# A change to a kernel

A Trainium2 kernel in raw Bass. Each change is traced through the code before it is run; then its result is given, and at the end why.

## The inputs

From the reference program:

~~~python
kernel_name = 'mk_conv_attn_hybrid_d2_conv_nchw512_r4_4c7895'
~~~

The reference program's inputs, by name, type and shape:

~~~text
x: float32 [4, 128, 16, 16]
L0_conv_wq: float32 [16, 128]
L0_conv_bq: float32 [16]
L0_conv_wk: float32 [16, 128]
L0_conv_bk: float32 [16]
L0_conv_wv: float32 [128, 128]
L0_conv_bv: float32 [128]
L0_conv_gamma: float32 [1]
L1_attn_Wk: float32 [128, 128]
L1_attn_Wq: float32 [128, 128]
L1_attn_Wv: float32 [128, 128]
L1_ffn_gate_w: float32 [8, 128]
L1_ffn_w1: float32 [8, 512, 128]
L1_ffn_b1: float32 [8, 512]
L1_ffn_w2: float32 [8, 128, 512]
L1_ffn_b2: float32 [8, 128]
~~~

## The kernel

This version passes the check below. Parts that the changes do not touch are left out, as marked.

~~~python
import numpy as np
import concourse.bass as bass
from concourse import mybir
from concourse.alu_op_type import AluOpType as ALU
from contextlib import ExitStack
B, C, H, W = 4, 128, 16, 16
TOK = H * W
T = B * TOK
HALF = T // 2
NHALF = T // HALF
C8 = C // 8
QK = 2 * C8
HEADS, DK = 8, 16
E, HID = 8, 512
MT = HID // 128
# ... lines 16 to 24 left out
def hybrid_program(nc, x_in, convw, convb, bv, gamma, attw, gate, w1, w2, b1, b2, consts, out):
# ... lines 26 to 28 left out
    comb_rows_dram = nc.dram_tensor("comb_rows", (NHALF, E, HALF), f32, kind="Internal").ap()
    with ExitStack() as ctx:
        def sb(name, shape, dt=f32):
            return ctx.enter_context(nc.sbuf_tensor(name, shape, dt))
        def sem(name):
            return ctx.enter_context(nc.semaphore(name))
        cst = sb("cst", [128, CONSTS])
        ident, avg, cen = cst[:, ID0:ID0 + 128], cst[:, AVG0:AVG0 + 128], cst[:, CEN0:CEN0 + 128]
        ones_par = cst[:, ONE0:ONE0 + 64].rearrange("p (g c) -> p g c", g=2)
# ... lines 38 to 59 left out
        sq = sb("sq", [128, T])
# ... lines 61 to 66 left out
        S = room[:, 2048:4096].rearrange("p (q w k v) -> p q w k v", q=WQ, w=W4, k=K8)
# ... lines 68 to 80 left out
        comb = sb("comb", [128, NHALF, TILES, E])
# ... lines 82 to 91 left out
        pairs = sb("pairs", [128, 2, 4, TOK])
# ... lines 93 to 103 left out
        PS = ctx.enter_context(nc.psum_tensor("PS", [128, 8, 512], f32))
        x_in_s = [sem(f"x_in{p}") for p in range(NHALF)]
        nv_ready, powers = sem("nv_ready"), sem("powers")
        convb_in, bv_in, czero, tzero = sem("convb_in"), sem("bv_in"), sem("czero"), sem("tzero")
        convw_in, attw_in, cst_in = sem("convw_in"), sem("attw_in"), sem("cst_in")
        w1_in, w2_in = [sem(f"w1_in{e}") for e in range(E)], [sem(f"w2_in{s}") for s in range(2)]
        w1h_ready, w1l_ready = sem("w1h_ready"), sem("w1l_ready")
        gamma_in, share_ready, spin_ready = sem("gamma_in"), sem("share_ready"), sem("spin_ready")
        proj_done, cq_ready, ck_ready = sem("proj_done"), sem("cq_ready"), sem("ck_ready")
        vT_done, vT_ready, energy_done = sem("vT_done"), sem("vT_ready"), sem("energy_done")
        cmax_ready, shifted, exp_ready = sem("cmax_ready"), sem("shifted"), sem("exp_ready")
        csum_ready, crcp_ready, A_ready = sem("csum_ready"), sem("crcp_ready"), sem("A_ready")
        last_A_ready = sem("last_A_ready")
        conv_done, t1_ready = sem("conv_done"), sem("t1_ready")
# ... lines 118 to 124 stand in the diff
        nmT_done, nmT_ready = sem("nmT_done"), sem("nmT_ready")
        score_done, prob_ready, paired, pv_done = sem("score_done"), sem("prob_ready"), sem("paired"), sem("pv_done")
        sums_done = sem("sums_done")
        rcp_ready, att_ready, t2_ready = sem("rcp_ready"), sem("att_ready"), sem("t2_ready")
        logits_done, x2h_ready, x2l_ready = sem("logits_done"), sem("x2h_ready"), sem("x2l_ready")
        gstep, gap_ready, gexp_ready, comb_ready = sem("gstep"), sem("gap_ready"), sem("gexp_ready"), sem("comb_ready")
        onehot_ready, gsum_ready, grcp_ready = sem("onehot_ready"), sem("gsum_ready"), sem("grcp_ready")
        combT_done, combT_ready, comb_out = sem("combT_done"), sem("combT_ready"), sem("comb_out")
        combB_in = [sem(f"combB_in{e}") for e in range(E)]
        w2h_ready, w2l_ready = sem("w2h_ready"), sem("w2l_ready")
        g_high = {name: sem(f"g_high_{name}") for name in ("act", "dve")}
        g_low = sem("g_low")
        up_done, gelu_done, down_done = sem("up_done"), sem("gelu_done"), sem("down_done")
        part_ready, acc_done, out_sent = sem("part_ready"), sem("acc_done"), sem("out_sent")
        block = ctx.enter_context(nc.Block())
        def cols(p):
            return slice(p * HALF, (p + 1) * HALF)
        RAW_BANKS = [((4, 5), (6, 7)), ((2, 3), (4, 5)), ((6, 7), (2, 3)), ((4, 5), (6, 7))]
        SCORE_BANKS = [[(0, 1), (2, 3)], [(0, 1), (4, 5)], [(2, 3), (0, 1)], [(4, 5), (2, 3)]] + 4 * [[(4, 5), (6, 7)]]
        PV_BANK = [6, 0, 4, 4]
        SUM_BANK = [7, 1, 5, 5]
        PAIRED = [True, True, True, False, True, True, True, True]
        NMT_BANK = [((0, 0), (0, TOK)), ((2, 0), (3, 0))]
        VISITS = NHALF * E
        LAGS = [1] * 9 + [2, 3, 4, 2, 3, 4] + [5, 2, 3, 4] * 2 + [5, 2] + [3] * (MT * VISITS - 25)
        STEPS = MT * VISITS
# ... lines 151 to 175 stand in the diff
            p = c.start // HALF
            return tiles[p][g][rows, c.start - p * HALF:c.stop - p * HALF]
        def probs_of(u):
            return (first_probs if u < 2 else shared_probs)[:, u % 2]
        def norm_tiles(n):
# ... lines 181 to 187 stand in the diff
        def weigh_visit(n):
            for k in range(VISITS):
                if n == MT * k + WEIGH_LAG - 2 * (k > E):
                    return k
            return None
        @block.sync
        def _(sp):
            for p in range(NHALF):
                sp.dma_start(x_sb[:, cols(p)], x_in[:, cols(p)]).then_inc(x_in_s[p], 16)
# ... lines 197 to 204 left out
            def comb_everywhere(p, part):
                if part == 0:
                    sp.wait_ge(combT_ready, p + 1)
                    sp.dma_start(comb_rows_dram[p], combT[:, cols(p)]).then_inc(comb_out, 16)
                    sp.wait_ge(comb_out, 16 * (p + 1))
                for e in range(E)[part * E // 2:(part + 1) * E // 2]:
                    if p:
                        sp.wait_ge(part_ready, e + 1)
# ... lines 213 to 216 left out
            for n in range(2):
                half = slice(n * E // 2, (n + 1) * E // 2)
                sp.dma_start(w2_sb[:, half, :], w2[:, half, :]).then_inc(w2_in[n], 16)
            for p in range(NHALF):
                comb_everywhere(p, 0)
                comb_everywhere(p, 1)
            for p in range(NHALF):
                sp.wait_ge(acc_done, E * (p + 1))
                sp.dma_start(out[:, cols(p)], t2[:, cols(p)]).then_inc(out_sent, 16)
            sp.wait_ge(out_sent, 16 * NHALF)
        @block.gpsimd
        def _(pool):
# ... lines 229 to 231 left out
            for p in range(NHALF):
# ... lines 233 to 243 left out
            def low_weights2(e):
                pool.wait_ge(w2h_ready, W2_ORDER.index(e) + 1)
                if e == W2_ORDER[0]:
                    pool.wait_ge(pv_done, 4)
                    pool.wait_ge(sums_done, 4)
                nc.gpsimd.tensor_tensor(w2l[e][:, :], w2_sb[:, e, :], w2h[e][:, :].bitcast(f32), ALU.subtract)\
                    .then_inc(w2l_ready, 1)
            def pair(u, s):
                j = slice(2 * s, 2 * s + 2)
                pool.wait_ge(prob_ready, 2 * u + s + 1)
                if u >= 2:
                    pool.wait_ge(sums_done, u - 1)
                nc.gpsimd.tensor_tensor(pairs[:, u % 2, j, :], probs_of(u)[:, j, 0, :], probs_of(u)[:, j, 1, :],
                                        ALU.add).then_inc(paired, 1)
            def accumulate(k, s, p):
                pool.wait_ge(part_ready, k + 1)
                if not (isinstance(k, int) and k == 0):
                    pool.wait_ge(acc_done, k)
                nc.gpsimd.tensor_tensor(t2[:, cols(p)], t2[:, cols(p)], part[:, s, :], ALU.add).then_inc(acc_done, 1)
            def rstd(n):
                pool.wait_ge(nv_ready, n + 1)
                if n >= 2:
                    pool.wait_ge(spread_done, n - 1)
                k = len(norm_tiles(n))
                nc.gpsimd.tensor_tensor(ny[:, n % 2, 0:k], nv[:, n % 2, 0:k], half_power[:, 0:k], ALU.pow)\
                    .then_inc(rstd_ready, 1)
            def gate_exp(p):
                pool.wait_ge(gap_ready, p + 1)
                nc.gpsimd.tensor_tensor(g_exp[:, :], euler[:, :], g_gap[:, :], ALU.pow).then_inc(gexp_ready, 1)
            pool.wait_ge(powers, 1)
# ... lines 274 to 286 stand in the diff
            rstd(4)
            for n in range(STEPS):
                for p in range(NHALF):
                    if n == GATING[p] + G_EXP:
                        gate_exp(p)
                if n == NORM + 2:
                    rstd(5)
                if n in SCORES:
                    for s in range(2):
                        pair(SCORES[n], s)
# ... lines 297 to 303 left out
        def _(act):
# ... lines 305 to 311 left out
            for p in range(NHALF):
                act.wait_ge(proj_done, p + 1)
                pair = slice(2 * p, 2 * p + 2)
# ... lines 315 to 323 left out
            def norm_square(n):
                c = NORM_COLS[n]
                act.wait_ge(centered, n + 1)
                nc.scalar.activation(sq[:, c], PS[:, CEN_BANK[n], 0:c.stop - c.start], ACT.Square).then_inc(sq_ready, 1)
            def norm_dev(n):
                c = NORM_COLS[n]
                nc.scalar.activation(dev[:, c], PS[:, CEN_BANK[n], 0:c.stop - c.start], ACT.Copy).then_inc(dev_ready, 1)
            def high_weights(e):
                act.wait_ge(w1_in[e], 16)
                nc.scalar.activation(w1h[e][:, :], w1raw[e][:, :], ACT.Copy).then_inc(w1h_ready, 1)
            def high_weights2(e):
                act.wait_ge(w2_in[e // (E // 2)], 16)
                act.wait_ge(w1l_ready, e + 1)
                nc.scalar.activation(w2h[e][:, :], w2_sb[:, e, :], ACT.Copy).then_inc(w2h_ready, 1)
            def high_gelu(n):
                act.wait_ge(gelu_done, n + 1)
                act.wait_ge(down_done, n - GR + 1)
                nc.scalar.activation(Gh[:, n % GR, :], G[:, n % GR, :], ACT.Copy)\
                    .then_inc(g_high["act"], 1)
            def heads_out(n, src, c):
                g = n // 2
                if n % 2 == 0:
                    nc.scalar.activation(part_of(kT, g, slice(None), c), src, ACT.Copy).then_inc(act_kq_ready, 1)
                else:
                    nc.scalar.activation(part_of(qT, g, slice(None), c), src, ACT.Identity, bias=row16).then_inc(act_kq_ready, 1)
            def first_heads(n):
# ... lines 350 to 356 stand in the diff
                act.wait_ge(qkv_done, 8 + n + 1)
                heads_out(n, PS[:, KQ_BANK[n], :], cols(1))
            def values_out(p):
                act.wait_ge(v_done, p + 1)
                act.wait_ge(vzero, 2 * (p + 1))
                dst = vpad[p][:, :, :, :].rearrange("p t h c -> p (t h c)")\
                    .rearrange("p (th r) -> p th r", r=64)
                src = PS[:, V_BANK[p], :].rearrange("p (th r) -> p th r", r=32)
                for par in range(2):
                    nc.scalar.activation(dst[:, :, 48 * par:48 * par + DK], src[:, :, DK * par:DK * (par + 1)], ACT.Copy)\
                        .then_inc(v_ready, 1)
            def exps(u, s):
                banks = SCORE_BANKS[u][s]
                act.wait_ge(score_done, 2 * u + s + 1)
                if u >= 4:
                    act.wait_ge(pv_done, u - 1)
                    act.wait_ge(sums_done, u - 1)
                nc.scalar.activation(probs_of(u)[:, 2 * s:2 * s + 2, :, :].rearrange("p a b c -> p (a b c)"),
                                     PS[:, banks[0]:banks[-1] + 1, :].rearrange("p a b -> p (a b)"), ACT.Exp,
                                     scale=DK ** -0.5).then_inc(prob_ready, 1)
            def gelu(n):
# ... lines 378 to 387 stand in the diff
                act.wait_ge(vT_done, i + 1)
                nc.scalar.activation(vT[:, 4 * i:4 * i + 4, :].rearrange("p a c -> p (a c)"), PS[:, 4 + i, :], ACT.Copy)\
                    .then_inc(vT_ready, 1)
            conv_exp(0)
            conv_exp(1)
            high_weights(0)
# ... lines 394 to 399 left out
            for n in range(2):
                norm_square(n)
            for n in range(2):
                norm_dev(n)
            norm_square(2)
            norm_dev(2)
# ... lines 406 to 416 stand in the diff
            norm_square(3)
            norm_dev(3)
            norm_square(4)
            norm_dev(4)
            other_heads(0)
            load_table(ACT.Gelu)
            other_heads(1)
            for n in range(STEPS):
                if n in SCORES:
                    for s in range(2):
                        exps(SCORES[n], s)
# ... lines 428 to 430 left out
                if n == VALUES_AT:
                    values_out(1)
                if n >= ACT_HIGH:
# ... lines 434 to 436 left out
                if n == NORM:
# ... lines 438 to 440 left out
        def _(dve):
# ... lines 442 to 446 left out
            for p in range(NHALF):
                dve.wait_ge(proj_done, p + 1)
                pair = slice(2 * p, 2 * p + 2)
                nc.vector.tensor_scalar(cq[32:32 + C8, pair, :, :, 1].rearrange("c b w h -> c (b w h)"),
                                        PS[96:96 + C8, p, :], convb_sb[96:96 + C8, 0:1], None, ALU.add).then_inc(cq_ready, 1)
                nc.vector.tensor_scalar(ck[0:C8, pair, :], PS[0:C8, p, 0:TOK].rearrange("c (b n) -> c b n", b=2),
                                        convb_sb[0:C8, 0:1], None, ALU.add).then_inc(ck_ready, 1)
# ... lines 454 to 461 left out
            def sums(q):
                dve.wait_ge(exp_ready, q + 1)
                nc.vector.tensor_reduce(csum[:, q], A[:, q * W4:(q + 1) * W4, :, :], AX.X, ALU.add)\
                    .then_inc(csum_ready, 1)
                dve.wait_ge(csum_ready, q + 1)
                nc.vector.reciprocal(crcp[:, q], csum[:, q]).then_inc(crcp_ready, 1)
# ... lines 468 to 474 left out
            sums(0)
            shift(2)
            sums(1)
            shift(3)
            sums(2)
            sums(3)
# ... lines 481 to 483 left out
            def conv_add(n):
# ... lines 485 to 489 left out
                nc.vector.scalar_tensor_tensor(
                    t1[:, c].rearrange("p (b n) -> p b n", b=k), PS[:, 4 + b:4 + b + k, 0:TOK],
                    gamma_sb[:, 0:1], x_sb[:, c].rearrange("p (b n) -> p b n", b=k),
                    ALU.mult, ALU.add).then_inc(t1_ready, 1)
# ... lines 494 to 498 left out
            def norm_variance(n):
                dve.wait_ge(var_done, n + 1)
                if n >= 2:
                    dve.wait_ge(rstd_ready, n - 1)
                k = len(norm_tiles(n))
                nc.vector.tensor_scalar(nv[:, n % 2, 0:k], PS[:, VAR_BANK[n], 0:k], EPS, None, ALU.add)\
                    .then_inc(nv_ready, 1)
            def norm_out(n):
                dve.wait_ge(dev_ready, n + 1)
                dve.wait_ge(spread_done, n + 1)
                c = NORM_COLS[n]
                nc.vector.tensor_tensor(xn[:, c], dev[:, c], PS[:, VAR_BANK[n], 0:c.stop - c.start],
                                        ALU.mult).then_inc(xn_ready, 1)
            def heads_out(n):
                g = n // 2
                dve.wait_ge(qkv_done, n + 1)
                src, c = PS[:, FIRST_KQ[n], 0:TOK], NORM_COLS[0]
                if n % 2 == 0:
                    nc.vector.tensor_copy(part_of(kT, g, slice(None), c), src).then_inc(dve_kq_ready, 1)
                else:
                    nc.vector.tensor_scalar(part_of(qT, g, slice(None), c), src, row16, None, ALU.add).then_inc(dve_kq_ready, 1)
# ... lines 520 to 531 left out
            def image_max_rows(b):
                tok = slice(b * TOK, (b + 1) * TOK)
                for g in range(2):
                    bank, c = NMT_BANK[b][g]
                    dve.wait_ge(nmT_done, 2 * b + (2 if b == 0 else g + 1))
                    nc.vector.tensor_tensor(part_of(kT, g, slice(None), tok), part_of(kT, g, slice(None), tok), PS[:, bank, c:c + TOK], ALU.add)\
                        .then_inc(nmT_ready, 1)
            def max_rows():
                for g in range(2):
# ... lines 541 to 552 stand in the diff
                nc.vector.reciprocal(att[:, b % 2, :], PS[:, SUM_BANK[b], 0:TOK]).then_inc(rcp_ready, 1)
                dve.wait_ge(rcp_ready, b + 1)
                dve.wait_ge(pv_done, 2 * (b + 1))
                nc.vector.tensor_tensor(att[:, b % 2, :], PS[:, PV_BANK[b], 0:TOK], att[:, b % 2, :], ALU.mult)\
                    .then_inc(att_ready, 1)
                dve.wait_ge(att_ready, b + 1)
                nc.vector.tensor_tensor(t2[:, tok], t1[:, tok], att[:, b % 2, :], ALU.add).then_inc(t2_ready, 1)
            def high_x2(n):
                c = NORM_COLS[n]
                dve.wait_ge(xn_ready, n)
# ... lines 563 to 570 left out
            def top_logits(p):
                dve.wait_ge(logits_done, p + 1)
                for t in range(TILES):
                    last = nc.vector.max(g_top[:, t, :], PS[:, GATE_BANK[p], t * E:(t + 1) * E])
                then(last)
            def top_experts(p):
                for t in range(TILES):
                    last = nc.vector.max_index(g_at[:, t, :], g_top[:, t, :], PS[:, GATE_BANK[p], t * E:(t + 1) * E])
                then(last)
# ... lines 580 to 584 left out
            def top_weights(p):
                dve.wait_ge(gexp_ready, p + 1)
                dve.wait_ge(onehot_ready, 2 * (p + 1))
                nc.vector.tensor_scalar(g_sum[:, :], g_exp[:, :], 1.0, None, ALU.add).then_inc(gsum_ready, 1)
# ... lines 589 to 591 left out
                then(nc.vector.tensor_tensor(g_oh1[:, :, :], g_oh1[:, :, :], g_oh2[:, :, :], ALU.add))
# ... lines 593 to 595 left out
            def comb_rows(p):
                dve.wait_ge(combT_done, p + 1)
                nc.vector.tensor_copy(combT[:, cols(p)], PS[0:E, GATE_BANK[p], :]).then_inc(combT_ready, 1)
            def high_gelu(n):
                dve.wait_ge(gelu_done, n + 1)
                if n == SPLIT0:
                    dve.wait_ge(pv_done, 4)
                    dve.wait_ge(sums_done, 4)
                if n >= SPLIT0 + GR:
                    dve.wait_ge(down_done, n - GR + 1)
                nc.vector.tensor_copy(Gh[:, n % GR, :], G[:, n % GR, :]).then_inc(g_high["dve"], 1)
            def low_gelu(n):
                dve.wait_ge(g_high[high_engine(n)], high_count(n))
                nc.vector.tensor_tensor(Gl[:, n % GR, :], G[:, n % GR, :], Gh[:, n % GR, :].bitcast(f32), ALU.subtract)\
                    .then_inc(g_low, 1)
            def weigh(k):
                dve.wait_ge(down_done, MT * (k + 1))
                dve.wait_ge(combB_in[k % E], 16 * (k // E + 1))
                if k >= 2:
                    dve.wait_ge(acc_done, k - 1)
                nc.vector.scalar_tensor_tensor(part[:, k % 2, :], PS[:, Y_BANK[k % 2], :], b2_sb[:, k % E:k % E + 1],
                                               combB[:, k % E, :], ALU.add, ALU.mult).then_inc(part_ready, 1)
            for n in range(3):
                conv_add(n)
# ... lines 620 to 625 stand in the diff
            dve.wait_ge(vzero, 2)
# ... lines 627 to 633 stand in the diff
            raw_max(2, 1)
# ... lines 635 to 642 stand in the diff
            norm_variance(4)
            for n in range(3, 5):
                norm_out(n)
                high_x2(n)
            for n in range(3, 5):
                low_x2(n)
            for n in range(STEPS):
# ... lines 650 to 655 left out
                if n == NORM + 1:
                    norm_variance(5)
                if n == NORM + 3:
# ... lines 659 to 664 left out
                for p in range(NHALF):
                    g = n - GATING[p]
                    if g == G_LOGITS:
                        top_logits(p)
                    if g == G_ORDER:
                        top_experts(p)
                    if g == G_WEIGHTS:
# ... lines 672 to 680 stand in the diff
            dve.wait_ge(acc_done, VISITS - 1)
            nc.vector.tensor_tensor(t2[:, cols(1)], t2[:, cols(1)], part[:, (VISITS - 1) % 2, :], ALU.add).then_inc(acc_done, 1)
        @block.tensor
        def _(pe):
            mm = nc.tensor.matmul
            def turn(count, bank=6):
                for _ in range(count):
                    mm(PS[:, bank, :], spin[:, 0:128], spin, start=True, stop=True)
# ... lines 689 to 691 left out
            for p in range(NHALF):
                pe.wait_ge(x_in_s[p], 16)
                x2 = x_sb[:, cols(p)].rearrange("c (b g n) -> c g b n", b=2, g=K2N)
                for g in range(K2N):
                    mm(PS[64 + 32 * g:64 + 32 * g + C8, p, :].rearrange("c (b w h) -> c b w h", b=2, w=W),
                       convw_sb[:, 0:C8], x_sb[:, cols(p)].rearrange("c (b h w) -> c b w h", b=2, h=H),
                       start=True, stop=True)
                for g in range(K2N):
                    last = mm(PS[32 * g:32 * g + C8, p, 0:TOK].rearrange("c (b n) -> c b n", b=2), convw_sb[:, C8:QK],
                              x2[:, g], start=True, stop=True)
                last.then_inc(proj_done, 1)
            def energy(q):
                if q == 0:
                    pe.wait_ge(cq_ready, 2 * NHALF)
                    pe.wait_ge(ck_ready, 2 * NHALF)
                for w in range(W4):
                    for b in range(B):
                        last = mm(PS[32 * b:32 * (b + 1), q, w * K8 * W:(w + 1) * K8 * W],
                                  cq[:, b, W4 * q + w, :, :].rearrange("c h k -> c (h k)"), ck[:, b, :],
                                  start=True, stop=True)
                last.then_inc(energy_done, 1)
            x_k = x_sb[:, :].rearrange("c (n k) -> c k n", k=K8)
            def conv_values(i):
                for k in range(4 * i, 4 * i + 4):
                    last = mm(PS[:, 4 + i, (k % 4) * C:(k % 4 + 1) * C], x_k[:, k, :], convw_sb[:, QK:QK + C],
                              start=False, stop=True, skip_group_check=True)
                    if k % 4 == 1:
                        turn(1)
                last.then_inc(vT_done, 1)
            def conv_bias(i):
# ... lines 722 to 724 left out
                mm(PS[:, 4 + i, :].rearrange("p (a c) -> p a c", c=C), share[:, :],
                   bv_sb[:, :].unsqueeze(1).broadcast_to([128, 4, C]), start=True, stop=False, skip_group_check=True)
            def conv_apply(g):
# ... lines 728 to 732 left out
                for k in range(K8):
                    for b in range(B):
                        rows = slice(32 * b, 32 * (b + 1))
                        last = mm(PS[:, 4 + b, g * 128:(g + 1) * 128], vT[rows, k, :],
                                  A[rows, 8 * g:8 * (g + 1), k, :], start=(k == 0), stop=(k == K8 - 1))
                        if g and k == K8 - 1:
                            last.then_inc(conv_done, 1)
            def norm_center(n):
                c = NORM_COLS[n]
                if n < 3:
                    pe.wait_ge(t1_ready, n + 1)
                else:
                    pe.wait_ge(t2_ready, (1, 2, 4)[n - 3])
                mm(PS[:, CEN_BANK[n], 0:c.stop - c.start], cen, (t1 if n < 3 else t2)[:, c], start=True, stop=True)\
# ... lines 747 to 754 stand in the diff
                last.then_inc(var_done, 1)
# ... lines 756 to 779 stand in the diff
                    .then_inc(qkv_done, 1)
            def project_other(n):
                w = 2 * (n % 2) + n // 2
                mm(PS[:, KQ_BANK[n], :], attw_sb[:, w * 128:(w + 1) * 128], xn[:, cols(1)], start=True, stop=True)\
                    .then_inc(qkv_done, 1)
            def project_half(n, i):
                if n == 0 and i == 0:
                    pe.wait_ge(other_xn, 1)
                w, c = 2 * (n % 2) + n // 2, HALF + i * TOK
                last = mm(PS[:, KQ_BANK[n], i * TOK:(i + 1) * TOK], attw_sb[:, w * 128:(w + 1) * 128],
                          xn[:, c:c + TOK], start=True, stop=True)
                if i:
                    last.then_inc(qkv_done, 1)
            def warm(stage, count, n=HID):
                pe.wait_ge(w1h_ready, 1)
# ... lines 795 to 801 stand in the diff
                              attw_sb[:, 512:640], start=True, stop=True)
                last.then_inc(v_done, 1)
            def head_rows(j):
                return slice(32 * j, 32 * j + 32)
            def raw_scores(t):
                b = t // 2
# ... lines 808 to 817 stand in the diff
                    for j in range(4):
                        last = mm(PS[:, RAW_BANKS[t][j // 2][j % 2], g * TOK:(g + 1) * TOK],
                                  part_of(kT, g, head_rows(j), slice(t * 128, (t + 1) * 128)),
                                  part_of(qT, g, head_rows(j), slice(b * TOK, (b + 1) * TOK)), start=True, stop=True)
                        if g and j % 2:
                            last.then_inc(raw_done, 1)
# ... lines 824 to 830 stand in the diff
                for j in range(4):
                    last = mm(PS[:, 4 + j, 0:TOK], part_of(kT, g, head_rows(j), slice(t * 128, (t + 1) * 128)),
                              part_of(qT, g, head_rows(j), slice(b * TOK, (b + 1) * TOK)), start=True, stop=True)
                last.then_inc(raw_done, 1)
            def image_max_transpose(b):
                pe.wait_ge(max_ready, 4 * (b + 1))
                if b:
                    pe.wait_ge(prob_ready, 2)
                else:
                    pe.wait_ge(v_ready, 2)
                for g in range(2):
                    bank, c = NMT_BANK[b][g]
                    for t in range(2):
                        last = nc.tensor.transpose(PS[:, bank, c + t * 128:c + (t + 1) * 128],
                                                   nmx[0][:, g, 2 * b + t, :], ident)
                    last.then_inc(nmT_done, 1)
            def max_transpose():
                pe.wait_ge(max_ready, 4 * TILES)
                for g in range(2):
                    for t in range(TILES):
                        last = nc.tensor.transpose(PS[:, 4 + g, t * 128:(t + 1) * 128], nmx[1][:, g, t, :], ident)
# ... lines 852 to 859 stand in the diff
                if u == 1 and s == 0:
                    pe.wait_ge(prob_ready, 1)
                if u == 1 and s == 1:
                    pe.wait_ge(max_ready, 4 * 2 - 1)
                if u == 2 and s == 0:
                    pe.wait_ge(prob_ready, 3)
                if u == 3 and s == 0:
                    pe.wait_ge(prob_ready, 5)
                tok = slice(b * TOK, (b + 1) * TOK)
                for mt in range(2):
                    m = slice(b * TOK + mt * 128, b * TOK + (mt + 1) * 128)
                    for a, bank in enumerate(SCORE_BANKS[u][s]):
                        rows = head_rows(2 * s + a)
                        last = mm(PS[:, bank, mt * TOK:(mt + 1) * TOK], part_of(qT, g, rows, m), part_of(kT, g, rows, tok),
                                  start=True, stop=True)
                last.then_inc(score_done, 1)
            def scores_of_four(u):
                b, g = u // 2, u % 2
                pe.wait_ge(nmT_ready, 6)
                pe.wait_ge(prob_ready, 2 * u)
                if u == 6:
                    pe.wait_ge(t2_ready, 3)
                tok = slice(b * TOK, (b + 1) * TOK)
                for mt in range(2):
                    m = slice(b * TOK + mt * 128, b * TOK + (mt + 1) * 128)
                    for j in range(4):
                        last = mm(PS[:, 4 + j, mt * TOK:(mt + 1) * TOK], part_of(qT, g, head_rows(j), m),
                                  part_of(kT, g, head_rows(j), tok), start=True, stop=True)
                        if mt and j % 2:
                            last.then_inc(score_done, 1)
            def values(u):
                b, g = u // 2, u % 2
                pe.wait_ge(prob_ready, 2 * u + 2)
# ... lines 893 to 896 left out
                for mt in range(2):
                    for j in range(4):
                        last = mm(PS[head_rows(j), PV_BANK[b], 0:TOK], vpad[b // 2][:, 2 * (b % 2) + mt, 2 * j + g, :],
                                  probs_of(u)[:, j, mt, :], start=(g == 0 and mt == 0), stop=(g == 1 and mt == 1),
                                  skip_group_check=True)
                last.then_inc(pv_done, 1)
# ... lines 903 to 911 stand in the diff
                    pe.wait_ge(prob_ready, 4 * b + 4)
                for mt in range(1 if PAIRED[u] else 2):
                    for j in range(4):
                        addend = pairs[:, u % 2, j, :] if PAIRED[u] else probs_of(u)[:, j, mt, :]
# ... lines 916 to 921 stand in the diff
                    last = mm(PS[:, GATE_BANK[p], t * E:(t + 1) * E], xn[:, p * HALF + t * 128:p * HALF + (t + 1) * 128],
                              gate_sb[:, :], start=True, stop=True)
                last.then_inc(logits_done, 1)
            def comb_rows(p):
                pe.wait_ge(comb_ready, p + 1)
                for t in range(TILES):
                    last = nc.tensor.transpose(PS[0:E, GATE_BANK[p], t * 128:(t + 1) * 128], comb[:, p, t, :], ident)
                last.then_inc(combT_done, 1)
            def up(n):
                e, p, m = n // MT % E, n // (MT * E), n % MT
                if m == 0 and p == 0:
                    pe.wait_ge(w1l_ready, e + 1)
                if n >= 2:
                    pe.wait_ge(gelu_done, n - 1)
                if n % (MT * E) == 0:
                    pe.wait_ge(x2h_ready, p + 2)
                o, ms = PS[:, U_BANK[n % 2], :], slice(m * 128, (m + 1) * 128)
                mm(o, w1h[e][:, ms], x2h[:, cols(p)], start=True, stop=False)
                mm(o, w1l[e][:, ms], x2h[:, cols(p)], start=False, stop=False)
                if n % (MT * E) == 0:
                    pe.wait_ge(x2l_ready, p + 2)
                mm(o, w1h[e][:, ms], x2l[:, cols(p)], start=False, stop=True).then_inc(up_done, 1)
            def down(n):
                k, m = n // MT, n % MT
                e = k % E
                if m == 0:
                    if k in (0, E // 2):
                        pe.wait_ge(w2_in[k // (E // 2)], 16)
                    if k >= 2:
# ... lines 951 to 958 stand in the diff
                if m == 0:
                    pe.wait_ge(w2l_ready, W2_ORDER.index(e) + 1)
# ... lines 961 to 967 stand in the diff
                conv_bias(i)
            for q in range(WQ):
                energy(q)
                turn(1)
            for i in range(2):
                conv_values(i)
# ... lines 974 to 977 left out
            pe.wait_ge(cst_in, 64)
            warm(0, 2)
            norm_center(0)
            norm_center(1)
            norm_var(0)
            norm_center(2)
# ... lines 984 to 1004 stand in the diff
                for s in range(2):
                    scores(u, s)
            image_max_transpose(1)
            values(0)
            scores(2, 0)
            scores(2, 1)
            sums(0)
            scores(3, 0)
            scores(3, 1)
            sums(1)
# ... lines 1015 to 1041 stand in the diff
                    project_v(1)
                for p in range(NHALF):
                    g = n - GATING[p]
                    if g == G_LOGITS:
                        logits(p)
                    if g == G_ROWS:
# ... lines 1048 to 1061 stand in the diff
                down(n)
def kernel(**inputs):
    import concourse.bacc as bacc
    from concourse.bass_utils import run_bass_kernel_spmd
    a = {k: np.asarray(v) for k, v in inputs.items()}
    def by_parity(w):
        w = w.reshape(C, HEADS // 2, 2, DK).transpose(0, 2, 1, 3)
# ... lines 1069 to 1100 left out
~~~

## The check

Each version is built for the chip and then run in the instruction-level simulator with its race detector on. The run must end, and the outputs must be finite and agree with the reference within bounds. A version can fail by a data race, a semaphore race, a deadlock, NaN or inf, wrong values, a read of memory that it has not written, or a refusal by the build. The simulator fills memory that was never written with NaN and refuses most reads of bytes that still belong to an earlier tile.

## Change 1, to the kernel above

~~~diff
--- before.py
+++ after.py
@@ -118,7 +118,7 @@
         table_loaded = sem("table_loaded")
         centered, dev_ready, sq_ready = sem("centered"), sem("dev_ready"), sem("sq_ready")
         var_done, spread_done, rstd_ready, xn_ready = sem("var_done"), sem("spread_done"), sem("rstd_ready"), sem("xn_ready")
-        spread_out, other_xn, unit2_paired = sem("spread_out"), sem("other_xn"), sem("unit2_paired")
+        spread_out, other_xn = sem("spread_out"), sem("other_xn")
         qkv_done, act_kq_ready, dve_kq_ready = sem("qkv_done"), sem("act_kq_ready"), sem("dve_kq_ready")
         v_done, v_ready, vzero = sem("v_done"), sem("v_ready"), sem("vzero")
         raw_done, max_ready = sem("raw_done"), sem("max_ready")
@@ -151,25 +151,30 @@
         WEIGH_LAG = 9
         NORM_COLS = 2 * [slice(0, TOK), slice(TOK, HALF), slice(HALF, T)]
         CEN_BANK = [0, 1, 2, 2, 3, 4]
-        VAR_BANK = [3, 5, 1, 6, 7, 5]
-        FIRST_KQ, SECOND_KQ = (6, 7, 4, 1), ((0, 0), (0, TOK), (1, 0), (1, TOK))
+        VAR_BANK = [3, 5, 4, 6, 7, 5]
+        OTHER_SPREAD_BANK = 2
+        FIRST_KQ, SECOND_KQ = (6, 7, 0, 1), ((0, 0), (0, TOK), (1, 0), (1, TOK))
         KQ_BANK = (4, 5, 6, 7)
-        V_BANK = [0, 4]
+        V_BANK = [0, 2]
         WARM_BANK = [3, 4, 0, 1]
         U_BANK, Y_BANK, GATE_BANK = (0, 1), (2, 3), (3, 4)
         GATING = [0, 32]
         RAW0, RAW_STEPS, NORM = 2, 8, 27
         SCORES, ATTENDS = {11: 4, 15: 5, 19: 6, 23: 7}, {16: 2, 24: 3}
+        LATE_SCORES = (19,)
         HEADS_AT = {0: (2, 3)}
-        VALUES_AT = 1
+        VALUES_AT = 10
         G_LOGITS, G_ORDER, G_EXP, G_WEIGHTS, G_ROWS = 0, 1, 2, 2, 4
         SPLIT0, ACT_HIGH = 3 * MT, 24
+        SPLIT = [n for n in range(SPLIT0, STEPS) if n not in (17, 18)]
         HIGH_W2 = {n: e for n, e in enumerate(W2_ORDER)}
         LOW_W2 = {n + 1: e for n, e in enumerate(W2_ORDER)}
         def high_engine(n):
             return "dve" if n < ACT_HIGH else "act"
         def high_count(n):
-            return sum(high_engine(k) == high_engine(n) for k in range(SPLIT0, n + 1))
+            return sum(high_engine(k) == high_engine(n) for k in SPLIT if k <= n)
+        def split_count(n):
+            return sum(k <= n for k in SPLIT)
         def downs(n):
             return range(max(0, n - LAGS[n - 1]) if n else 0, n + 1 - LAGS[n])
         def part_of(tiles, g, rows, c):
@@ -181,7 +186,7 @@
             cols = NORM_COLS[n]
             return range(cols.start // 128, cols.stop // 128)
         def paired_by(u, s):
-            return 2 * sum(PAIRED[k] and k != 2 for k in range(u)) + s + 1
+            return 2 * sum(PAIRED[:u]) + s + 1
         def raw_slot(n):
             r = n - RAW0
             return (TILES + r // 2, r % 2) if 0 <= r < RAW_STEPS else None
@@ -274,13 +279,13 @@
             rstd(0)
             rstd(1)
             for e in range(E):
-                if e == 4:
+                if e == 1:
                     rstd(2)
-                if e == 5:
+                if e == 7:
                     pool.wait_ge(spread_out, 1)
                     nc.gpsimd.tensor_tensor(xn[:, cols(1)], dev[:, cols(1)], sq[:, cols(1)], ALU.mult).then_inc(other_xn, 1)
                 low_weights(e)
-            for u in range(2):
+            for u in range(3):
                 for s in range(2):
                     pair(u, s)
             rstd(3)
@@ -350,7 +355,7 @@
                 act.wait_ge(qkv_done, n + 1)
                 heads_out(n, PS[:, FIRST_KQ[n], 0:TOK], NORM_COLS[0])
             def second_heads(n):
-                act.wait_ge(qkv_done, 6 if n < 2 else 8)
+                act.wait_ge(qkv_done, 4 + n + 1)
                 bank, c = SECOND_KQ[n]
                 heads_out(n, PS[:, bank, c:c + TOK], NORM_COLS[1])
             def other_heads(n):
@@ -378,10 +383,10 @@
                 c = MT * (n // MT % E) + n % MT
                 act.wait_ge(up_done, n + 1)
                 k = n - GR
-                if 0 <= k < SPLIT0:
+                if k in SPLIT:
+                    act.wait_ge(g_low, split_count(k))
+                elif k >= 0:
                     act.wait_ge(down_done, k + 1)
-                if k >= SPLIT0:
-                    act.wait_ge(g_low, k - SPLIT0 + 1)
                 nc.scalar.activation(G[:, n % GR, :], PS[:, U_BANK[n % 2], :], ACT.Gelu, bias=b1_sb[:, c:c + 1])\
                     .then_inc(gelu_done, 1)
             def conv_values_out(i):
@@ -406,11 +411,12 @@
             act.wait_ge(cst_in, 64)
             for n in range(2):
                 first_heads(n)
-            for n in range(4):
+            second_heads(0)
+            act.wait_ge(spread_done, 3)
+            nc.scalar.activation(sq[:, cols(1)], PS[:, OTHER_SPREAD_BANK, :], ACT.Copy).then_inc(spread_out, 1)
+            for n in range(1, 4):
                 second_heads(n)
             values_out(0)
-            act.wait_ge(spread_done, 3)
-            nc.scalar.activation(sq[:, cols(1)], PS[:, VAR_BANK[2], :], ACT.Copy).then_inc(spread_out, 1)
             for u in range(4):
                 for s in range(2):
                     exps(u, s)
@@ -541,12 +547,6 @@
                     dve.wait_ge(nmT_done, 4 + g + 1)
                     nc.vector.tensor_tensor(part_of(kT, g, slice(None), cols(1)), part_of(kT, g, slice(None), cols(1)), PS[:, 4 + g, :], ALU.add)\
                         .then_inc(nmT_ready, 1)
-            def pair_unit2(s):
-                j = slice(2 * s, 2 * s + 2)
-                dve.wait_ge(prob_ready, 2 * 2 + s + 1)
-                dve.wait_ge(sums_done, 1)
-                nc.vector.tensor_tensor(pairs[:, 0, j, :], probs_of(2)[:, j, 0, :], probs_of(2)[:, j, 1, :], ALU.add)\
-                    .then_inc(unit2_paired, 1)
             def attend(b):
                 tok = slice(b * TOK, (b + 1) * TOK)
                 dve.wait_ge(sums_done, 2 * (b + 1))
@@ -620,6 +620,7 @@
             norm_variance(0)
             norm_variance(1)
             norm_out(0)
+            norm_variance(2)
             norm_out(1)
             for n in range(2, 4):
                 heads_out(n)
@@ -627,7 +628,6 @@
             raw_max(0, 0)
             raw_max(0, 1)
             raw_max(1, 0)
-            norm_variance(2)
             raw_max(1, 1)
             raw_max(2, 0)
             image_max_rows(0)
@@ -635,8 +635,6 @@
             raw_max(3, 0)
             raw_max(3, 1)
             image_max_rows(1)
-            for s in range(2):
-                pair_unit2(s)
             attend(0)
             attend(1)
             norm_variance(3)
@@ -672,9 +670,9 @@
                         top_weights(p)
                     if g == G_ROWS:
                         comb_rows(p)
-                if SPLIT0 <= n < ACT_HIGH:
+                if n in SPLIT and n < ACT_HIGH:
                     high_gelu(n)
-                if n >= SPLIT0:
+                if n in SPLIT:
                     low_gelu(n)
             weigh(VISITS - 1)
             dve.wait_ge(part_ready, VISITS)
@@ -747,8 +745,6 @@
                     .then_inc(centered, 1)
             def norm_var(n):
                 pe.wait_ge(sq_ready, n + 1)
-                if n == 2:
-                    pe.wait_ge(act_kq_ready, 6)
                 for j, t in enumerate(norm_tiles(n)):
                     last = mm(PS[:, VAR_BANK[n], j:j + 1], sq[:, t * 128:(t + 1) * 128], avg[:, 0:1],
                               start=True, stop=True)
@@ -756,24 +752,27 @@
             def norm_spread(n):
                 pe.wait_ge(rstd_ready, n + 1)
                 for j in range(len(norm_tiles(n))):
-                    last = nc.tensor.transpose(PS[:, VAR_BANK[n], j * 128:(j + 1) * 128],
+                    last = nc.tensor.transpose(PS[:, OTHER_SPREAD_BANK if n == 2 else VAR_BANK[n], j * 128:(j + 1) * 128],
                                                ny[:, n % 2, j:j + 1].broadcast_to([128, 128]), ident)
                 last.then_inc(spread_done, 1)
             def project_first(n):
                 if n == 0:
                     pe.wait_ge(xn_ready, 1)
                     pe.wait_ge(t1_ready, 3)
-                if n == 3:
-                    pe.wait_ge(dev_ready, 2)
+                if n >= 2:
+                    pe.wait_ge(dev_ready, n - 1)
                 w = 2 * (n % 2) + n // 2
                 mm(PS[:, FIRST_KQ[n], 0:TOK], attw_sb[:, w * 128:(w + 1) * 128], xn[:, 0:TOK], start=True, stop=True)\
                     .then_inc(qkv_done, 1)
             def project_second(n):
                 if n == 0:
                     pe.wait_ge(xn_ready, 2)
-                    pe.wait_ge(dev_ready, 1)
                 if n == 2:
                     pe.wait_ge(dve_kq_ready, 2)
+                if n == 1:
+                    pe.wait_ge(act_kq_ready, 3)
+                if n == 3:
+                    pe.wait_ge(act_kq_ready, 5)
                 w = 2 * (n % 2) + n // 2
                 bank, c = SECOND_KQ[n]
                 mm(PS[:, bank, c:c + TOK], attw_sb[:, w * 128:(w + 1) * 128], xn[:, TOK:HALF], start=True, stop=True)\
@@ -795,7 +794,10 @@
                 for _ in range(count):
                     mm(PS[:, WARM_BANK[stage], 0:n], w1h[0][:, 0:128], w1h[0][:, 0:n], start=True, stop=True)
             def project_v(p):
-                pe.wait_ge(act_kq_ready, 7 if p else 4)
+                if p:
+                    pe.wait_ge(part_ready, 1)
+                else:
+                    pe.wait_ge(act_kq_ready, 6)
                 for t in range(TILES):
                     last = mm(PS[:, V_BANK[p], t * 128:(t + 1) * 128],
                               xn[:, p * HALF + t * 128:p * HALF + (t + 1) * 128],
@@ -808,10 +810,11 @@
                 if t == 0:
                     pe.wait_ge(act_kq_ready, 2)
                     pe.wait_ge(dve_kq_ready, 2)
+                    pe.wait_ge(nv_ready, 3)
                 else:
                     pe.wait_ge(max_ready, 2 * t - 1)
                 if t == 1:
-                    pe.wait_ge(dev_ready, 3)
+                    pe.wait_ge(spread_out, 1)
                 if t == 2:
                     pe.wait_ge(act_kq_ready, 6)
                 for g in range(2):
@@ -824,7 +827,6 @@
             def raw_heads(t, g):
                 if t == TILES and g == 0:
                     pe.wait_ge(act_kq_ready, 10)
-                    pe.wait_ge(v_ready, 2 * NHALF)
                 else:
                     pe.wait_ge(max_ready, 2 * t + g)
                 b = t // 2
@@ -852,8 +854,6 @@
                     last.then_inc(nmT_done, 1)
             def scores(u, s):
                 b, g = u // 2, u % 2
-                if u == 0 and s == 0:
-                    pe.wait_ge(spread_out, 1)
                 if u == 0 and s == 1:
                     pe.wait_ge(max_ready, 6)
                 pe.wait_ge(nmT_ready, 2 * (b + 1))
@@ -903,9 +903,7 @@
             def sums(u):
                 b, g = u // 2, u % 2
                 pe.wait_ge(prob_ready, 2 * u + 2)
-                if u == 2:
-                    pe.wait_ge(unit2_paired, 2)
-                elif PAIRED[u]:
+                if PAIRED[u]:
                     pe.wait_ge(paired, paired_by(u, 1))
                 if g == 0 and b >= 2:
                     pe.wait_ge(t2_ready, b)
@@ -916,6 +914,15 @@
                         last = mm(PS[head_rows(j), SUM_BANK[b], 0:TOK], ones_par[:, g, :], addend,
                                   start=(g == 0 and mt == 0), stop=(g == 1), skip_group_check=True)
                 last.then_inc(sums_done, 1)
+            def sums_of_two(u, s):
+                b, g = u // 2, u % 2
+                pe.wait_ge(prob_ready, 2 * u + s + 1)
+                for mt in range(2):
+                    for j in range(2 * s, 2 * s + 2):
+                        last = mm(PS[head_rows(j), SUM_BANK[b], 0:TOK], ones_par[:, g, :], probs_of(u)[:, j, mt, :],
+                                  start=False, stop=True, skip_group_check=True)
+                if s:
+                    last.then_inc(sums_done, 1)
             def logits(p):
                 pe.wait_ge(xn_ready, 4 + p)
                 for t in range(TILES):
@@ -951,8 +958,10 @@
                         pe.wait_ge(part_ready, k - 1)
                     if k == 1:
                         pe.wait_ge(combT_ready, 1)
+                    if k == 2:
+                        pe.wait_ge(v_ready, 2 * NHALF)
                 y, ms = PS[:, Y_BANK[k % 2], :], slice(m * 128, (m + 1) * 128)
-                if n < SPLIT0:
+                if n not in SPLIT:
                     pe.wait_ge(gelu_done, n + 1)
                     mm(y, w2_sb[:, e, ms], G[:, n % GR, :], start=(m == 0), stop=(m == MT - 1)).then_inc(down_done, 1)
                     return
@@ -961,7 +970,7 @@
                 pe.wait_ge(g_high[high_engine(n)], high_count(n))
                 mm(y, w2h[e][:, ms], Gh[:, n % GR, :], start=(m == 0), stop=False)
                 mm(y, w2l[e][:, ms], Gh[:, n % GR, :], start=False, stop=False)
-                pe.wait_ge(g_low, n - SPLIT0 + 1)
+                pe.wait_ge(g_low, split_count(n))
                 mm(y, w2h[e][:, ms], Gl[:, n % GR, :], start=False, stop=(m == MT - 1)).then_inc(down_done, 1)
             turn(1)
             for i in range(2):
@@ -984,21 +993,20 @@
             norm_var(1)
             warm(1, 1)
             norm_spread(0)
-            warm(1, 1)
+            norm_var(2)
             norm_spread(1)
             pe.wait_ge(attw_in, 16)
             for n in range(4):
                 project_first(n)
             project_second(0)
+            raw_scores(0)
+            norm_spread(2)
             project_second(1)
-            raw_scores(0)
+            raw_scores(1)
             project_second(2)
             project_second(3)
-            raw_scores(1)
-            norm_var(2)
             project_v(0)
             raw_scores(2)
-            norm_spread(2)
             image_max_transpose(0)
             raw_scores(3)
             for u in range(2):
@@ -1015,27 +1023,30 @@
             values(1)
             sums(2)
             values(2)
-            sums(3)
+            sums_of_two(3, 0)
+            sums_of_two(3, 1)
             values(3)
             norm_center(3)
             project_half(0, 0)
             norm_center(4)
             norm_var(3)
+            project_half(0, 1)
             norm_var(4)
-            project_half(0, 1)
             norm_spread(3)
             project_half(1, 0)
             norm_spread(4)
             project_half(1, 1)
-            warm(3, 3)
+            warm(3, 1)
             for n in range(STEPS):
                 if raw_slot(n):
                     raw_heads(*raw_slot(n))
+                if n in SCORES and n not in LATE_SCORES:
+                    scores_of_four(SCORES[n])
+                up(n)
+                if n in LATE_SCORES:
+                    scores_of_four(SCORES[n])
                 if n == RAW0 + RAW_STEPS:
                     max_transpose()
-                if n in SCORES:
-                    scores_of_four(SCORES[n])
-                up(n)
                 for h in HEADS_AT.get(n, ()):
                     project_other(h)
                 if n == VALUES_AT:
@@ -1048,14 +1059,14 @@
                         comb_rows(p)
                 if n == NORM:
                     norm_center(5)
+                if n == NORM + 1:
+                    norm_var(5)
                 for d in downs(n):
                     down(d)
                 if n in ATTENDS:
                     for u in (2 * ATTENDS[n], 2 * ATTENDS[n] + 1):
                         sums(u)
                         values(u)
-                if n == NORM + 1:
-                    norm_var(5)
                 if n == NORM + 2:
                     norm_spread(5)
             for n in range(STEPS - LAGS[-1], STEPS):
~~~

### Trace

1. Hunks in order.
- `unit2_paired`, DVE `pair_unit2` go; POOL pairs u=0..2; `paired_by` counts unit 2.
- `VAR_BANK[2]` 1→4; `OTHER_SPREAD_BANK`=2; `FIRST_KQ[2]` 4→0; `V_BANK[1]` 4→2; `LATE_SCORES`; `VALUES_AT` 10; `SPLIT` skips 17, 18; `split_count`.
- POOL: `rstd(2)` at e=1, `xn` product at e=7.
- ACT: `second_heads` waits `qkv_done` 5+n; `gelu` waits by `SPLIT`; spread copy moved, reads bank 2.
- DVE: `norm_variance(2)` earlier; gelu split by `SPLIT`.
- PE: waits changed in `norm_var`, `project_first`, `project_second`, `project_v`, `raw_scores`, `raw_heads`, `scores`, `sums`, `down`; new `sums_of_two`; order changed before and inside the loop.

2. New PE order: `norm_spread(0)` (bank 3), `norm_var(2)` (4), `norm_spread(1)` (5), first 0..3 (6, 7, 0, 1), second0 (0), raw0 (4–7), spread2 (2), second1 (0), raw1 (2–5), second2, second3 (1), v0 (0), raw2 (6, 7, 2, 3), max transpose 0 (0), raw3 (4–7). The Trainium skill, "PSUM — Partial Sum Buffer", states that matmuls complete in program order, and that two engines on one bank and quadrant collide even at disjoint columns.

3. Bank 4. `norm_var(2)` waits `sq_ready` 3. Earlier DVE reader: `conv_add(0)`; `norm_center(2)` waits `t1_ready` 3, which closes it. `warm(1, 1)` is on the same queue. raw0 overwrites after the new `nv_ready` 3. Bank 5 in raw0: read by `norm_out(1)`, and second0 waited `xn_ready` 2. Banks 6, 7: `act_kq_ready` 2.

4. Bank 0. `project_first(2)` waits `dev_ready` 1 (`norm_dev(0)`); `sq_ready` was already awaited. DVE `heads_out(2)` reads bank 0 columns 0:256 after `qkv_done` 3 and raises `dve_kq_ready` to 1. `project_second(0)` writes `SECOND_KQ[0]` = bank 0, columns 0:256, right after `project_first(3)`. Does it wait for that read? Its only wait is `pe.wait_ge(xn_ready, 2)`. DVE order is `norm_out(0)`, `norm_variance(2)`, `norm_out(1)`, then `heads_out(2)`, `heads_out(3)`. So `xn_ready` 2 comes from an instruction before `heads_out(2)`. The `dve_kq_ready` 2 wait sits under `if n == 2`, and in `raw_scores(0)`, both after second0. The waits in `project_first` are `xn_ready` 1, `t1_ready` 3, `dev_ready` 1 and 2; none follows `heads_out(2)`. Before the change `heads_out(2)` read bank 4, so bank 0 had no such reader. Now PE overwrites the same bytes that DVE reads, with nothing between them. DVE is released by `qkv_done` 3 while PE issues first3 and then second0 at once. This is an unordered write against a read, on every schedule.

5. Could the context of `project_second` hold another wait? The hunk prints the function from `def project_second(n):` to its `mm` without a gap: waits for n = 0, 2, 1, 3 only. The driver prints `for n in range(4): project_first(n)` directly followed by `project_second(0)`. The finding of step 4 stands.

6. Rest of banks 0 and 1. second1 writes bank 0 columns 256:512 after `act_kq_ready` 3 (`second_heads(0)`), ordered. second2 writes bank 1 after `dve_kq_ready` 2 (`heads_out(3)`). second3 waits `act_kq_ready` 5, which is `second_heads(2)`. v0 waits 6, past `second_heads(1)`. `second_heads(n)` waits `qkv_done` 5..8, matching second0..3.

7. Bank 2. spread2 writes over `CEN_BANK[2]`, read by `norm_dev(2)`. The `dev_ready` 3 wait has left raw1; raw0 waits `act_kq_ready` 2, and `first_heads` follow `norm_dev(2)` on the ACT queue, which the same PSUM page calls strict FIFO. This is covered, through queue order. `spread_done` order is 0, 1, 2 still. raw1 waits `spread_out` 1 before banks 2, 3. Bank 3 was read by `norm_out(0)`, behind `xn_ready`. The removed `spread_out` wait in `scores` is implied by raw1.

8. Deadlock among the moved items? `norm_var(2)` needs ACT `norm_square(2)`, which needs `centered` 3, issued earlier. DVE `norm_variance(2)` needs `var_done` 3 and `rstd_ready` 1; PE reaches `norm_var(2)` after `norm_spread(0)`, needing only `rstd(0)`. POOL `rstd(2)` needs `nv_ready` 3 and `spread_done` 1. spread2 needs `rstd_ready` 3. ACT waits `spread_done` 3 after `second_heads(0)`; PE gets to spread2 past raw0 with `act_kq_ready` 2 only. No cycle. The copy into `sq[:, cols(1)]` follows `norm_var(2)`'s read through `spread_done` 3.

9. Pairs. `paired_by(u, 1)`: u=0→2, 1→4, 2→6, 4→8 (`PAIRED[:4]` sums to 3), 7→14. POOL increments 6 before the loop, then 2 per unit 4..7, total 14. `pair(2, s)` waits `sums_done` 1 and `prob_ready` 5, 6; `rstd(3)` follows and is needed only at `norm_spread(3)`. `sums_of_two(3, s)` waits `prob_ready` 7, 8, accumulates into bank 1 with `start=False` onto the group opened by `sums(2)`; it increments once, after s=1. Counts agree.

10. `SPLIT`. It is 12..16, 19..63. `high_count` for DVE: n=16→5, 19→6; DVE increments only for n in `SPLIT`, so it matches; `split_count` matches `g_low`. `down(17)`, `down(18)` use `w2_sb` and G directly, after `gelu_done`. `gelu` waits `down_done` k+1 for k=17, 18. The value of `GR` is left out, so a cycle through `LAGS` cannot be run by hand.

11. `project_v(1)` at n=10 into bank 2 = `Y_BANK[0]`. With `LAGS` 1, down 0..3 precede it; it waits `part_ready` 1 (`weigh(0)`, visit n=9). `downs(9)` = range(8, 8) is empty, `downs(10)` range(8, 8), `downs(11)` range(8, 8), `downs(12)` range(8, 11): `down(8)` (k=2) comes at n=12 and waits `v_ready` 4. ACT `values_out(1)` is at n=10. Ordered. `values(4)` at n=16 reads `vpad[1]` after `down(8)`. The removed `v_ready` wait in `raw_heads` guarded bank 4, which v1 no longer uses. `max_transpose` moves after `up(10)`, still before `scores_of_four(4)` at n=11, which waits `nmT_ready` 6.

12. Late items. `scores_of_four(6)` after `up(19)` keeps its own waits. `norm_var(5)` before the downs at n=28 waits `sq_ready` 6; the ACT lines at `NORM` are left out. `project_half(0, 1)` before `norm_var(4)` writes bank 4, apart from banks 6, 7. No new memory, and operands are of kinds legal for their engines: POOL touches SBUF only.

13. Weighing. The certain fault is step 4: `project_second(0)` overwrites bank 0 columns 0:256 with no wait on `dve_kq_ready` 1, against DVE `heads_out(2)`. It comes early, before any loop step whose lines are left out, and ahead of the queue-order closure in step 7. The forecast is a data race on PSUM bank 0.

Verdict before the run: it fails with a data race (chance of passing: 6 in 100).

### Result

The version failed with a data race.

~~~text
PsumBankConflict: PSUM bank conflict (core 0): DVE READ(PS) and the earlier PE WRITE(PS) both use PSUM bank 0, partitions 0-31, and nothing orders them: the earlier instruction is PE instruction #184 and engine DVE is only synchronized with PE instructions through #182.
Prior Instruction I-1372 :  PE Matmult wait:S[xn_ready]>=2 out=[dt.float32@PS_set:[[4096, 128], [1, 256]]] in=[dt.float32@xn_set+256:[[1024, 128], [1, 256]], dt.float32@attw_sb_set:[[640, 128], [1, 128]]] start_tensor_calc=True stop_tensor_calc=True tile_size=(128, 128) tile_position=(0, 0)  update:S[qkv_done]++1
Current Instruction I-803 : DVE TensorCopy wait:S[qkv_done]>=3 out=[dt.float32@first_kT1_set:[[512, 128], [1, 256]]] in=[dt.float32@PS_set:[[4096, 128], [1, 256]]]  update:S[dve_kq_ready]++1
~~~

## Trying a fix

Step 4 found this. The earlier PE write #184, waiting `xn_ready` 2, is `project_second(0)`; the DVE TensorCopy I-803, waiting `qkv_done` 3, is `heads_out(2)` on bank 0. That copy raises `dve_kq_ready` to 1, so `project_second(0)` must wait for that count.

~~~diff
--- before.py
+++ after.py
@@ -768,4 +768,5 @@
                 if n == 0:
                     pe.wait_ge(xn_ready, 2)
+                    pe.wait_ge(dve_kq_ready, 1)
                 if n == 2:
                     pe.wait_ge(dve_kq_ready, 2)
~~~

The added wait puts the write of `project_second(0)` behind the bank 0 read of `heads_out(2)`. That read needs only `qkv_done` 3, raised by PE earlier, so no cycle arises. The increment of `heads_out(3)` follows the counted one on the same queue, so it does not race. The remaining risk is a hidden second fault: `norm_spread(2)` relies on ACT queue order behind `norm_dev(2)`, and some loop lines are left out. Chance of passing: 90 in 100.

The patched version passed the check.

The run confirms the added wait in the simulator; the patched version was not run on a chip. The patch cures the fault and gives up the overlap of `project_second(0)` with `heads_out(2)`. "must wait for that count" is too strong: bank 4 for `FIRST_KQ[2]`, with a wait on `nv_ready` 3 before `project_first(2)`, would also order the banks. No run tested that, nor any other hunk alone.

## Why change 1 failed

The rule comes from the Trainium skill, "PSUM — Partial Sum Buffer": two engines must be kept apart by a semaphore on each bank and quadrant. In the kernel before the change the third first projection sat in bank 4, next written by `raw_scores(0)` behind `dve_kq_ready` 2.

A chip could be harmed (not run): the same page says colliding reads return wrong data with `PSUM_COLLISION`, and a late copy would put the second projection into `first_kT1`.

The trace in hindsight. The forecast of a data race was right. Step 4 decided it, and step 5 confirmed that no wait was hidden; both hold.

In step 9, `rstd(3)` "is needed only at `norm_spread(3)`" is false: `norm_variance(5)` also waits for `rstd_ready` 4. This had no effect on the finding.

Step 3 rested on left-out lines of `conv_add`, step 11 on the left-out call of `weigh`; steps 10 and 12 declared their gaps. The trace named no second fault. The patched version keeps the queue-order closure of step 7 and the loop of step 10, so the simulator accepts both; that settles nothing about the chip.

To carry over. When a change edits a PSUM bank table in raw Bass, list for each reassigned bank its writer, its reader and the next writer in PE order. Check that the next writer, or an instruction before it on the PE queue, waits on a count raised by that reader or by something ordered after it. A count raised by an earlier instruction of the reader's engine is not enough.
